# Cross-attention layer, alignment path, path-masked context and quantised feed-forward layer

A Trainium2 kernel in raw Bass, and a series of changes to it. Each change is traced through the code, then its result is given.

The kernel runs four phases over 32 batches: an attention layer, an alignment recurrence, a path trace and a last layer with quantised weights. In the attention phase each engine runs its own `iteration` over batches, software-pipelined so that one trip works on batches `i.off(2)` to `i.off(-2)`. Queries and keys are split into three bf16 parts in `qp` and `kp`, stored to DRAM, and reloaded as stacked rows of `qst[b.p]` and `kst[b.p]` so that one matmul sums six part products. Order between engines comes from counting semaphores such as `k_parts` and `s2_mm`, mostly waited for through `done`, which returns at once for a fixed count of zero or less. Many dependences inside the vector engine are held by `Chain`, which counts its ticks on one semaphore.

## The inputs

The reference program's inputs, by name, type and shape:

~~~text
x: float32 [32, 256, 256]
ctx_1024: float32 [32, 256, 256]
g_xattn: float32 [2]
g_ffn: float32 [2]
L0_xattn_wq: float32 [256, 256]
L0_xattn_wk: float32 [256, 256]
L0_xattn_wv: float32 [256, 256]
L0_xattn_wo: float32 [256, 256]
L0_ffn_fast_b: float32 [16, 16]
L0_ffn_w_fc: float32 [1024, 256]
L0_ffn_w_proj: float32 [256, 1024]
L0_ffn_u: float32 [1024, 16]
L0_ffn_v: float32 [16, 256]
L0_ffn_gate: float32 []
L1_ffn_w1: float32 [1024, 256]
L1_ffn_b1: float32 [1024]
L1_ffn_w2: float32 [256, 1024]
L1_ffn_b2: float32 [256]
~~~

## The kernel

This version passes the check below. Parts that the changes do not touch are left out, as marked.

~~~python
from contextlib import ExitStack
import numpy as np
import concourse.bass as bass
from concourse import mybir
F32 = mybir.dt.float32
BF16 = mybir.dt.bfloat16
I32 = mybir.dt.int32
ALU = mybir.AluOpType
ACT = mybir.ActivationFunctionType
AX = mybir.AxisListType
P = 128
NB, S, D = 32, 256, 256
NH, DH = 16, 16
F = 1024
RANK = 16
T = S // P
C = D // P
FT = F // P
EPS = 1e-5
BIG = 3.0e38
MAGIC = 12582912.0
RSQRT_SEED = float(0x5F3759DF)
HPG = 4
NG = NH // HPG
HW = P // HPG
NPAIR = 8
Q_PARTS = [0, 1, 0, 1, 2, 0]
K_PARTS = [0, 0, 1, 1, 0, 2]
MAXROW = DH * len(Q_PARTS)
ROWS = 16
NCH = S // ROWS
class Batch:
    def __init__(self, half, p):
        self.half, self.p = half, p
        self.n = 2 * half + p
    def off(self, k):
        k += self.p
        return Batch(self.half + k // 2, k % 2)
def done(eng, sem, count, most, tick=None):
    if isinstance(count, int):
        if count <= 0:
            return
        count = min(count, most)
        eng.wait_ge(sem, count)
        return
    eng.wait_ge(sem, count)
    if tick is not None:
        eng.sem_inc(tick, 1)
class Chain:
    def __init__(self, eng, sem):
        self.eng, self.sem, self.base, self.n = eng, sem, 0, 0
    def tick(self, ins):
        self.n += 1
        ins.then_inc(self.sem, 1)
    def link(self, ins):
        self.tick(ins)
        self.hold()
    def hold(self):
        self.eng.wait_ge(self.sem, self.base + self.n)
    def tick_event(self):
        self.n += 1
        self.eng.sem_inc(self.sem, 1)
def moments(v, ch, src, w, slot):
    for t in range(T):
        ch.tick(v.bn_stats(w["st"][:, T * slot + t, :], src[:, t, :]))
    ch.hold()
    ch.tick_event()
    for t in range(T):
        ch.tick(v.bn_aggr(w["mv"][:, T * slot + t, :], w["st"][:, T * slot + t, :]))
    ch.hold()
def norm_factors(v, ch, w, lo, hi):
    c = slice(T * lo, T * hi)
    ch.link(v.tensor_scalar(w["v"][:, c], w["mv"][:, c, 1], EPS, None, ALU.add))
    newton_rsqrt(v, ch, w["v"][:, c], w["y"][:, c], w["a"][:, c])
# ... lines 75 to 80 left out
def attention_phase(nc, io, scr):
    with ExitStack() as ctx:
        def sb(name, shape, dt=F32):
            return ctx.enter_context(nc.sbuf_tensor(name, shape, dt))
        def sem(name):
            return ctx.enter_context(nc.semaphore(name))
# ... lines 87 to 99 left out
        cD = [sb(f"cD{p}", [P, C, S]) for p in range(2)]
        qp, kp = sb("qp", [P, 3, C, S], BF16), sb("kp", [P, 3, C, S], BF16)
        qr, kr = sb("qr", [P, C, S]), sb("kr", [P, C, S])
        qst = [sb(f"qst{p}", [P, NH, S], BF16) for p in range(2)]
        kst = [sb(f"kst{p}", [P, NH, S], BF16) for p in range(2)]
        vw = [sb(f"vw{p}", [P, T, NH, HW]) for p in range(2)]
        nmax = sb("nmax", [P, 2 * NH])
# ... lines 107 to 119 left out
        junk = sb("junk", [P, D])
        wk_ = {"st": sb("ln_st", [P, 3 * T, 6]), "mv": sb("ln_mv", [P, 3 * T, 2]), "v": sb("ln_v", [P, 3 * T]),
               "y": sb("ln_y", [P, 3 * T]), "a": sb("ln_a", [P, 3 * T])}
        setup_weights(nc, io, dict(wqT=wqT, wkT=wkT, wvT=wvT, woT=woT, wfcT=wfcT, wprT=wprT, ident=ident,
                                   ones=ones, sel=sel, gates=gates, vw=vw, qst=qst, kst=kst))
        sc = [ctx.enter_context(nc.psum_tensor(f"sc{r}", [P, 4, S], F32)) for r in range(2)]
        oacc = ctx.enter_context(nc.psum_tensor("oacc", [P, 2, S], F32))
        wb = [ctx.enter_context(nc.psum_tensor(f"wb{r}", [P, 2, S], F32)) for r in range(3)]
        names = ["xhat_t", "ctx_t", "q_mm", "k_mm", "v_mm", "max_t", "sum_bc", "wo_mm", "xh2_t",
                 "fc_mm", "pr_mm", "y_t", "bb_mm", "ab_mm", "s1_mm", "s2_mm", "av_mm",
                 "xT_cp", "cT_cp", "qh_cp", "kh_cp", "vw_cp", "x2T_cp", "relu", "expd", "o_cp", "yT_cp", "bb_cp",
                 "dist", "aa_half", "aa_sum",
                 "ln1", "q_rem", "k_rem", "maxed", "max_split", "recip", "normed", "x1_res", "ln2", "x2_res", "ln3",
                 "d_part",
                 "q_parts_mid", "k_parts_mid", "q_parts", "k_parts", "squared", "y_sq", "maxrow_zero", "cD_cp",
                 "q_out", "k_out", "max_in", "x2_out", "d_out", "vchain", "sp_tick", "pool_tick"]
        e = {n: sem(n) for n in names}
        x_in = [sem(f"x_in{p}") for p in range(2)]
        c_in = [sem(f"c_in{p}") for p in range(2)]
        xr_in = [sem(f"xr_in{p}") for p in range(2)]
        q_in = [sem(f"q_in{p}") for p in range(2)]
        k_in = [sem(f"k_in{p}") for p in range(2)]
        NQ = len(Q_PARTS)
        FC_BANKS = (0, 1, 2, 0)
# ... lines 144 to 158 left out
                iteration(Batch(h, 1))
            if chain:
                assert chain.n - start == step
                chain.base = (NB // 2 - 4) * step
            for n in range(NB - 2, NB + 2):
                iteration(Batch(n // 2, n % 2))
        def there(b):
            return not isinstance(b.n, int) or 0 <= b.n < NB
        @block.sync
        def _(sp):
            def w(s, count, most=NB):
                done(sp, s, count, most, e["sp_tick"])
            def load_x_ctx(b):
                w(e["ln1"], b.n - 1)
                sp.dma_start(xin[b.p][:], x_d[b.n].rearrange(tok, p=P)).then_inc(x_in[b.p], 16)
                w(e["ctx_t"], b.n - 1)
                w(e["aa_sum"], b.n - 1)
                sp.dma_start(cin[b.p][:], c_d[b.n].rearrange(tok, p=P)).then_inc(c_in[b.p], 16)
            def load_res(b):
                w(e["x1_res"], b.n - 1)
                sp.dma_start(xres[b.p][:], x_d[b.n].rearrange(tok, p=P)).then_inc(xr_in[b.p], 16)
            def restack(b):
                for parts, made, out, dram, st, inn, order in (
                        (qp, "q_parts", "q_out", scr["q"], qst, q_in, Q_PARTS),
                        (kp, "k_parts", "k_out", scr["k"], kst, k_in, K_PARTS)):
                    w(e[made], b.n + 1)
                    w(inn[1 - b.p], 16 * NQ * (b.off(-1).half + 1), 16 * NQ * NB)
                    sp.dma_start(dram.rearrange("a (m p) t -> p (a m) t", p=P),
                                 parts[:].rearrange("p a m t -> p (a m) t")).then_inc(e[out], 16)
                for out, dram, st, inn, order in (("q_out", scr["q"], qst, q_in, Q_PARTS),
                                                  ("k_out", scr["k"], kst, k_in, K_PARTS)):
                    w(e["s2_mm"], NPAIR * (b.n - 1), NPAIR * NB)
                    w(e[out], 16 * (b.n + 1), 16 * NB)
                    for blk, part in enumerate(order):
                        sp.dma_start(st[b.p][DH * blk:DH * blk + DH, :, :],
                                     dram[part].rearrange("(h r) t -> r h t", r=DH)).then_inc(inn[b.p], 16)
            def max_rows(b):
                w(e["max_split"], b.n + 1)
                w(e["s1_mm"], NPAIR * (b.n + 1), NPAIR * NB)
                for part in range(2):
                    sp.dma_start(qst[b.p][MAXROW + part:MAXROW + part + 1, :, :].rearrange("o h (a t) -> o (h a) t", t=P),
                                 nsp[:, part:part + 1, :].rearrange("m o t -> m o t")).then_inc(e["max_in"], 16)
            def store_x2(b):
                w(e["x2_res"], b.n + 1)
                sp.dma_start(scr["x2"][b.n].rearrange(tok, p=P), x2[:]).then_inc(e["x2_out"], 16)
            def store_d(b):
                w(e["dist"], b.n + 1)
                sp.dma_start(scr["d"].rearrange("(t p) b s -> p t b s", p=P)[:, :, b.n, :], dd[:])\
                    .then_inc(e["d_out"], 16)
            load_x_ctx(Batch(0, 0))
            def iteration(i):
                if there(i.off(2)):
                    load_x_ctx(i.off(2))
                if there(i):
                    load_res(i)
                    max_rows(i)
                if there(i.off(-2)):
                    store_x2(i.off(-2))
                if there(i.off(1)):
                    restack(i.off(1))
                if there(i.off(-2)):
                    store_d(i.off(-2))
# ... lines 221 to 224 left out
        def _(pe):
            def w(s, count, most=NB):
                done(pe, e[s] if isinstance(s, str) else s, count, most)
            def transposes(dst, src):
                for c in range(C):
                    for t in range(T):
                        last = pe.transpose(dst[:, c, t * P:t * P + P], src[:, t, c * P:c * P + P], ident[:])
                return last
            def turn_x(b):
                w("ln1", b.n + 1)
                w("max_split", b.n)
                w("qh_cp", b.n), w("q_rem", b.n)
                transposes(wb[0], xhat).then_inc(e["xhat_t"], 1)
            def turn_ctx(b):
                w(c_in[b.p], 16 * (b.half + 1), 16 * NB)
                w("vw_cp", b.n), w("x1_res", b.n - 1)
                transposes(wb[1], cin[b.p]).then_inc(e["ctx_t"], 1)
# ... lines 242 to 247 left out
            def keys(b):
                w("cT_cp", b.n + 1)
                project(b, wkT, cT[b.p], 1, "k_mm")
            def queries(b):
                w("xT_cp", b.n + 1)
                project(b, wqT, xT, 0, "q_mm")
            def values_proj(b):
                w("kh_cp", b.n + 1), w("k_rem", b.n + 1)
                for t in range(T):
                    for c in range(C):
# ... lines 258 to 276 left out
            def scores1(b, c):
# ... lines 278 to 281 left out
                if c == 0:
                    w(q_in[b.p], 16 * NQ * (b.half + 1), 16 * NQ * NB)
                    w(k_in[b.p], 16 * NQ * (b.half + 1), 16 * NQ * NB)
                    w("maxrow_zero", b.n - 1)
                for u in range(4):
                    h, t = 2 * c + u // 2, u % 2
                    last = pe.matmul(sc[c % 2][:, u, :], qst[b.p][:, h, t * P:t * P + P], kst[b.p][:, h, :],
                                     start=True, stop=True)
                last.then_inc(e["s1_mm"], 1)
            def max_transpose(b):
                w("maxed", NPAIR * (b.n + 1), NPAIR * NB)
                w("relu", 4 * (b.n - 1), 4 * NB)
                w("qh_cp", b.n + 1), w("q_rem", b.n + 1)
                pe.transpose(wb[0][0:2 * NH, 0, 0:P], nmax[:], ident[:]).then_inc(e["max_t"], 1)
            def scores2(b, c):
# ... lines 297 to 302 left out
                for u in range(4):
                    h, t = 2 * c + u // 2, u % 2
                    last = pe.matmul(sc[c % 2][:, u, :], kst[b.p][:, h, t * P:t * P + P], qst[b.p][:, h, :],
                                     start=True, stop=True)
                last.then_inc(e["s2_mm"], 1)
# ... lines 308 to 318 left out
            def xh2_transposes(b):
                w("ln2", b.n + 1)
                w("x1_res", b.n + 1), w("vw_cp", b.n + 3)
                transposes(wb[1], xh2).then_inc(e["xh2_t"], 1)
            def fc(b, k):
                bank = FC_BANKS[k]
                if k == 0:
                    w("x2T_cp", b.n + 1)
                    w("d_part", b.n), w("max_split", b.n + 2)
                    w("qh_cp", b.n + 3), w("q_rem", b.n + 3)
                elif k == 1:
                    w("bb_cp", b.n)
# ... lines 331 to 349 left out
            def y_transposes(b):
                w("ln3", b.n + 1)
                w("qh_cp", b.n + 4), w("q_rem", b.n + 4)
                w("max_split", b.n + 3)
                transposes(wb[0], yn).then_inc(e["y_t"], 1)
# ... lines 355 to 367 left out
            def iteration(i):
                a, z, y = i.off(1), i.off(-1), i.off(-2)
                for k in range(4):
                    if there(y):
                        fc(y, k)
                    if there(i):
                        scores1(i, 2 * k)
                        scores1(i, 2 * k + 1)
                if there(z):
                    out_proj(z)
                if there(i):
                    max_transpose(i)
                if there(y):
                    proj(y, 0)
                if there(a):
                    turn_x(a)
                    turn_ctx(a)
                if there(y):
                    proj(y, 1)
                for c in range(NPAIR):
                    if there(i):
                        scores2(i, c)
                        if c % 2 == 1 and c >= 3:
                            values(i, (c - 3) // 2)
                    if there(a):
                        if c == 0:
                            keys(a)
                        if c == 2:
                            queries(a)
                        if c == 4:
                            values_proj(a)
                    if there(i) and c == 6:
                        sums(i, 0)
                if there(y):
                    y_transposes(y)
                if there(i):
                    values(i, NG - 1)
                if there(z):
                    xh2_transposes(z)
                if there(y):
                    products(y)
                    row_norms(y)
                if there(i):
                    sums(i, 1)
            run(iteration, pe)
        @block.scalar
        def _(act):
            def w(s, count, most=NB):
                done(act, e[s] if isinstance(s, str) else s, count, most)
            def copy_group(b, g):
                w("av_mm", NG * b.n + g + 1, NG * NB)
                w("normed", 2 * (b.n - 1) + g // 2 + 1, 2 * NB)
                act.activation(osb[:, g, :], oacc[:, g % 2, :], ACT.Copy).then_inc(e["o_cp"], 1)
            def xT_copy(b):
                w("xhat_t", b.n + 1), w("q_mm", b.n)
                act.activation(xT[:], wb[0][:], ACT.Copy).then_inc(e["xT_cp"], 1)
            def cT_copy(b):
                w("ctx_t", b.n + 1), w("cD_cp", b.n - 1), w("v_mm", b.n - 1)
                act.activation(cT[b.p][:], wb[1][:], ACT.Copy).then_inc(e["cT_cp"], 1)
            def kh_copy(b):
                w("k_mm", b.n + 1), w("k_out", 16 * b.n, 16 * NB)
                act.activation(kp[:, 0, :, :], wb[1][:], ACT.Copy).then_inc(e["kh_cp"], 1)
            def qh_copy(b):
                w("q_mm", b.n + 1), w("q_out", 16 * b.n, 16 * NB)
                act.activation(qp[:, 0, :, :], wb[0][:], ACT.Copy, scale=1.0 / 16).then_inc(e["qh_cp"], 1)
            def values_copy(b):
                w("v_mm", b.n + 1), w("av_mm", NG * (b.n - 1), NG * NB)
                for t in range(T):
                    last = act.activation(vw[b.p][:, t, :, 0:DH], wb[1][:, t, :].rearrange("p (h m) -> p h m", m=DH),
                                          ACT.Copy)
                last.then_inc(e["vw_cp"], 1)
            def ctx_squares(b):
                w("cD_cp", b.n - 1)
                for t in range(T):
                    if t:
                        act.wait_ge(e["aa_half"], b.n + 1)
                    ins = act.activation(junk[:], cin[b.p][:, t, :], ACT.Square, accum_out=aa[b.p][:, t:t + 1])
                    ins.then_inc(e["aa_half"] if t == 0 else e["aa_sum"], 1)
            def xh2_copy(b):
                w("xh2_t", b.n + 1), w("fc_mm", 4 * b.n, 4 * NB)
                act.activation(x2T[:], wb[1][:], ACT.Copy).then_inc(e["x2T_cp"], 1)
            def relu(b, k):
                w("fc_mm", 4 * b.n + k + 1, 4 * NB)
                w("squared", 4 * b.n + k - 1, 4 * NB)
                act.activation(rl[:, k % 2], wb[FC_BANKS[k]][:], ACT.Relu).then_inc(e["relu"], 1)
            def exps(b, c):
                w("s2_mm", NPAIR * b.n + c + 1, NPAIR * NB)
                w("av_mm", NG * b.n + c // 2 - 1, NG * NB)
                act.activation(pt[c % 4][:], sc[c % 2][:], ACT.Exp).then_inc(e["expd"], 1)
            def yT_copy(b):
                w("y_t", b.n + 1), w("ab_mm", b.n), w("y_sq", b.n)
                act.activation(yT[:], wb[0][:], ACT.Copy).then_inc(e["yT_cp"], 1)
            def bb_copy(b):
                w("bb_mm", b.n + 1), w("d_part", b.n)
                act.activation(bbs[:], wb[1][:, 0, :], ACT.Copy).then_inc(e["bb_cp"], 1)
            def distance(b):
                w("d_part", b.n + 1), w("d_out", 16 * b.n, 16 * NB), w("cD_cp", b.n + 1)
                for t in range(T):
                    last = act.activation(dd[:, t, :], dt_[:, t, :], ACT.Relu, bias=aaD[b.p][:, t:t + 1])
                last.then_inc(e["dist"], 1)
            def iteration(i):
                a, z, y = i.off(1), i.off(-1), i.off(-2)
                if there(y):
                    for k in range(4):
                        relu(y, k)
                if there(a):
                    xT_copy(a)
                    cT_copy(a)
                for c in range(NPAIR):
                    if there(i):
                        exps(i, c)
                        if c % 2 == 1 and c >= 3:
                            copy_group(i, (c - 3) // 2)
                    if there(a):
                        if c == 1:
                            kh_copy(a)
                        if c == 3:
                            qh_copy(a)
                        if c == 5:
                            values_copy(a)
                if there(y):
                    yT_copy(y)
                if there(z):
                    xh2_copy(z)
                if there(i):
                    copy_group(i, NG - 1)
                if there(y):
                    bb_copy(y)
                if there(a):
                    ctx_squares(a)
                if there(y):
                    distance(y)
            run(iteration, act)
        @block.vector
        def _(v):
            ch = Chain(v, e["vchain"])
            def w(s, count, most=NB):
                done(v, e[s] if isinstance(s, str) else s, count, most)
            def apply_norm(dst, src, s, slot):
                for t in range(T):
                    col = T * slot + t
                    last = v.tensor_scalar(dst[:, t, :], src[:, t, :], wk_["mv"][:, col, 0:1],
                                           wk_["y"][:, col:col + 1], ALU.subtract, ALU.mult)
                last.then_inc(e[s], 1)
            def x_moments(b):
                w(x_in[b.p], 16 * (b.half + 1), 16 * NB)
                moments(v, ch, xin[b.p], wk_, 0)
            def ln1(b):
                w("xhat_t", b.n)
                apply_norm(xhat, xin[b.p], "ln1", 0)
# ... lines 518 to 530 left out
            def ln2(b):
                w("xh2_t", b.n)
                apply_norm(xh2, x1[b.p], "ln2", 1)
            def k_remainder(b):
                w("k_mm", b.n + 1), w("kh_cp", b.n + 1), w("k_parts", b.n)
                v.tensor_tensor(kr[:], wb[1][:], kp[:, 0, :, :], ALU.subtract).then_inc(e["k_rem"], 1)
            def q_remainder(b):
                w("q_mm", b.n + 1), w("qh_cp", b.n + 1), w("q_parts", b.n)
                v.scalar_tensor_tensor(qr[:], wb[0][:], 1.0 / 16, qp[:, 0, :, :], ALU.mult, ALU.subtract)\
                    .then_inc(e["q_rem"], 1)
            def maxima(b, c):
                w("s1_mm", NPAIR * b.n + c + 1, NPAIR * NB)
                if c == 0:
                    w("max_t", b.n)
                v.tensor_reduce(nmax[:, 4 * c:4 * c + 4], sc[c % 2][:], AX.X, ALU.max, negate=True)\
                    .then_inc(e["maxed"], 1)
# ... lines 547 to 557 left out
            def ln3(b):
                w("y_t", b.n)
                apply_norm(yn, x2, "ln3", 2)
# ... lines 561 to 569 left out
            def iteration(i):
                a, nx, z, y = i.off(1), i.off(2), i.off(-1), i.off(-2)
                if there(i):
                    for c in range(NPAIR):
                        maxima(i, c)
                    split_max(i)
                slots = [k for k, b in enumerate((nx, z, y)) if there(b)]
                if there(z):
                    residual1(z)
                if there(nx):
                    x_moments(nx)
                if there(y):
                    residual2(y)
                if there(a):
                    k_remainder(a)
                if slots:
                    norm_factors(v, ch, wk_, slots[0], slots[-1] + 1)
                if there(y):
                    ln3(y)
                if there(a):
                    q_remainder(a)
                if there(z):
                    ln2(z)
                if there(nx):
                    ln1(nx)
                if there(y):
                    w("ln3", y.n + 1)
                if there(z):
                    w("ln2", z.n + 1)
                if there(nx):
                    w("ln1", nx.n + 1)
                if there(i):
                    normalise(i, 0)
                if there(y):
                    distance_part(y)
                if there(i):
                    normalise(i, 1)
            run(iteration, v, ch)
        @block.gpsimd
        def _(pool):
            def w(s, count, most=NB):
                done(pool, e[s], count, most, e["pool_tick"])
            def parts(b):
                for rem, made, r, pt_, out in (("k_rem", "k_parts", kr, kp, "k_out"), ("q_rem", "q_parts", qr, qp, "q_out")):
                    w(rem, b.n + 1), w(out, 16 * b.n, 16 * NB)
                    pool.tensor_copy(pt_[:, 1, :, :], r[:]).then_inc(e[made + "_mid"], 1)
                    w(made + "_mid", b.n + 1)
                    pool.tensor_tensor(pt_[:, 2, :, :], r[:], pt_[:, 1, :, :], ALU.subtract).then_inc(e[made], 1)
            def squares(b):
                for k in range(4):
                    w("relu", 4 * b.n + k + 1, 4 * NB)
                    if k == 0:
                        w("pr_mm", b.n)
                    pool.tensor_tensor(r2[:, 2 * k:2 * k + 2, :], rl[:, k % 2], rl[:, k % 2], ALU.mult)\
                        .then_inc(e["squared"], 1)
            def y_squares(b):
                w("yT_cp", b.n + 1), w("bb_mm", b.n)
                pool.tensor_tensor(ysq[:], yT[:], yT[:], ALU.mult).then_inc(e["y_sq"], 1)
            def zero_max_rows(b):
                w("s2_mm", NPAIR * (b.n + 1), NPAIR * NB)
                w("cD_cp", b.n + 1)
                pool.memset(qst[b.p][MAXROW:MAXROW + 2, :, :].bitcast(F32), 0.0).then_inc(e["maxrow_zero"], 1)
                w("maxrow_zero", b.n + 1)
            def keep_ctx(b):
                w("aa_sum", b.n + 1), w("dist", b.n - 1)
                pool.tensor_copy(aaD[b.p][:], aa[b.p][:])
                w("cT_cp", b.n + 1), w("ab_mm", b.n - 1)
                pool.tensor_copy(cD[b.p][:], cT[b.p][:]).then_inc(e["cD_cp"], 1)
            def iteration(i):
                a, z, y = i.off(1), i.off(-1), i.off(-2)
                if there(z):
                    keep_ctx(z)
                    zero_max_rows(z)
                if there(y):
                    squares(y)
                if there(a):
                    parts(a)
                if there(y):
                    y_squares(y)
            run(iteration, pool)
def setup_weights(nc, io, o):
    with ExitStack() as ctx:
        def sb(name, shape, dt=F32):
            return ctx.enter_context(nc.sbuf_tensor(name, shape, dt))
        def sem(name):
            return ctx.enter_context(nc.semaphore(name))
# ... lines 656 to 663 left out
        ps = [ctx.enter_context(nc.psum_tensor(f"su{r}", [P, 512], F32)) for r in range(4)]
# ... lines 665 to 668 left out
        NLOAD = 12
# ... lines 670 to 684 left out
        def _(pool):
# ... lines 686 to 690 left out
            for p in range(2):
                pc.link(pool.memset(o["vw"][p][:], 0.0))
                pc.link(pool.memset(o["qst"][p][MAXROW:P, :, :], 0.0))
                pc.link(pool.memset(o["kst"][p][MAXROW:P, :, :], 0.0))
            pc.link(pool.affine_select(out=o["ident"][:], in_=o["ident"][:], compare_op=ALU.not_equal, fill=1.0,
                                       base=0, pattern=[[-1, P]], channel_multiplier=1))
# ... lines 697 to 700 left out
            for p in range(2):
                pc.link(pool.memset(o["kst"][p][MAXROW:MAXROW + 2, :, :], 1.0))
                pc.link(pool.memset(o["vw"][p][:, :, :, DH:DH + 1], 1.0))
            pool.wait_ge(loaded, 16 * NLOAD)
# ... lines 705 to 707 left out
        def _(act):
            act.wait_ge(loaded, 16 * NLOAD)
            act.activation(o["gates"][:], gin[:, 0:4], ACT.Tanh).then_inc(tanhd, 1)
            act.wait_ge(tanhd, 1)
# ... lines 712 to 779 left out
def alignment_phase(nc, io, scr):
    with ExitStack() as ctx:
        def sb(name, shape, dt=F32):
            return ctx.enter_context(nc.sbuf_tensor(name, shape, dt))
        def sem(name):
            return ctx.enter_context(nc.semaphore(name))
# ... lines 786 to 791 left out
        block = ctx.enter_context(nc.Block())
        dram_d = scr["d"].rearrange("i b s -> b i s")
        @block.sync
        def _(sp):
            sp.dma_start(dist[0][:], dram_d[:, 0:ROWS, :]).then_inc(d_in[0], 16)
            sp.dma_start(dist[1][:], dram_d[:, ROWS:2 * ROWS, :]).then_inc(d_in[1], 16)
            sp.wait_ge(edge, 1)
            sp.dma_start(scr["r"][:, 0:1, :], cost[1][:, ROWS - 1:ROWS, :]).then_inc(v_out, 16)
            sp.wait_ge(v_out, 16)
            sp.sem_inc(edge, 1)
            def chunk(h, p, more):
                done(sp, costed, 2 * h + p + 1, NCH, tick)
                sp.dma_start(scr["r"][:, bass.ds((2 * h + p) * ROWS + 1, ROWS), :], cost[p][:]).then_inc(r_out[p], 16)
                if more:
                    sp.dma_start(dist[p][:], dram_d[:, bass.ds((2 * h + p + 2) * ROWS, ROWS), :]).then_inc(d_in[p], 16)
# ... lines 807 to 815 left out
            def chunk(h, p):
                act.wait_ge(d_in[p], 16 * (h + 1))
                act.activation(dist[p][:], dist[p][:], ACT.Sqrt).then_inc(rooted, 1)
# ... lines 819 to 849 left out
def path_phase(nc, io, scr, vin, vout):
    with ExitStack() as ctx:
        def sb(name, shape, dt=F32):
            return ctx.enter_context(nc.sbuf_tensor(name, shape, dt))
        def sem(name):
            return ctx.enter_context(nc.semaphore(name))
        W = S + 1
# ... lines 857 to 868 left out
        ps = [ctx.enter_context(nc.psum_tensor(f"pp{r}", [P, 512], F32)) for r in range(4)]
# ... lines 870 to 877 left out
        def _(sp):
            def load(n, h, p):
                sp.dma_start(cur[p][:], scr["r"][n, 1:S + 1, :].rearrange("(t p) s -> p t s", p=P)).then_inc(r_in[p], 16)
                sp.dma_start(prv[p][:], scr["r"][n, 0:S, :].rearrange("(t p) s -> p t s", p=P)).then_inc(r_in[p], 16)
            def store(n, h, p):
                done(sp, stepped, n + 1, NB, tick)
                sp.dma_start(scr["g"].rearrange("(t p) b s -> p t b s", p=P)[:, :, n, :], step[p][:]).then_inc(g_out[p], 16)
            load(0, 0, 0)
            load(1, 0, 1)
# ... lines 887 to 893 left out
            for p in range(2):
                sp.wait_ge(g_out[p], 16 * NB // 2)
            dram_g = scr["g"].rearrange("i b s -> b i s")
            def rows_in(k, p):
                sp.dma_start(rows[p][:], dram_g[:, bass.ds((NCH - 1 - k) * ROWS, ROWS), :]).then_inc(g_in[p], 16)
# ... lines 899 to 985 left out
def last_layer_phase(nc, io, scr, vin, vout, out):
    with ExitStack() as ctx:
        def sb(name, shape, dt=F32):
            return ctx.enter_context(nc.sbuf_tensor(name, shape, dt))
        def sem(name):
            return ctx.enter_context(nc.semaphore(name))
# ... lines 992 to 1003 left out
        xq, xqT = sb("xq", [P, T, D], BF16), sb("xqT", [P, C, S], BF16)
        st, mv = sb("st3", [P, T, 6]), sb("mv3", [P, T, 2])
        var, amax, y, tmp, q = (sb(n, [P, 2 * T]) for n in ("var4", "amax4", "y4", "tmp4", "q4"))
        back_ = [sb(f"back{p}", [P, 2 * T]) for p in range(2)]
# ... lines 1008 to 1015 left out
        pe_x = ctx.enter_context(nc.psum_tensor("pe_x", [P, T, D], F32))
        pt_x = ctx.enter_context(nc.psum_tensor("pt_x", [P, C, S], BF16))
        ph = [ctx.enter_context(nc.psum_tensor(f"ph{t}", [P, F], F32)) for t in range(T)]
        pt_h = ctx.enter_context(nc.psum_tensor("pt_h", [P, FT, P], BF16))
        po = ctx.enter_context(nc.psum_tensor("po", [P, T, D], F32))
# ... lines 1021 to 1029 left out
        def there(b):
            return not isinstance(b.n, int) or 0 <= b.n < NB
# ... lines 1032 to 1053 left out
        def _(sp):
            def w(s, count, most=NB):
                done(sp, s, count, most, e["tick_sp3"])
            def load(b):
                w(e["expand"], b.n - 1)
                w(e["x3_res"], b.n - 1)
                sp.dma_start(x2[b.p][:], scr["x2"][b.n].rearrange(tok, p=P)).then_inc(x_in[b.p], 16)
                sp.dma_start(cx[b.p][:], io["ctx_1024"][b.n].rearrange(tok, p=P)).then_inc(x_in[b.p], 16)
            def store(b):
                w(e["x4_res"], b.n + 1)
                sp.dma_start(out[b.n].rearrange(tok, p=P), xo[b.p][:]).then_inc(o_out[b.p], 16)
            load(Batch(0, 0))
            def iteration(i):
                if there(i.off(3)):
                    load(i.off(3))
                if there(i.off(-1)):
                    store(i.off(-1))
# ... lines 1071 to 1075 left out
            def w(s, count, most=NB):
                done(pe, e[s] if isinstance(s, str) else s, count, most)
# ... lines 1078 to 1111 left out
            def iteration(i):
                if there(i.off(2)):
                    expand(i.off(2))
                if there(i.off(1)):
                    hidden(i.off(1))
                if there(i):
                    output(i)
            run(iteration, pe)
        @block.scalar
        def _(act):
            def w(s, count, most=NB):
                done(act, e[s] if isinstance(s, str) else s, count, most)
# ... lines 1124 to 1131 left out
            def turn_x(b):
                w("x_scaled", b.n + 1), w("xq_t", b.n)
                act.activation(xq[:], xr[:], ACT.Copy, bias=-MAGIC).then_inc(e["x_round"], 1)
                w("xq_t", b.n + 1), w("h_mm", 2 * b.n, 2 * NB)
                act.activation(xqT[:], pt_x[:], ACT.Copy).then_inc(e["xqT_cp"], 1)
            def turn_h(b):
                for t in range(T):
                    w("hq_t", 2 * b.n + t + 1, 2 * NB), w("o_mm", b.n)
                    act.activation(hqT[t][:], pt_h[:], ACT.Copy).then_inc(e["hqT_cp"], 1)
            def iteration(i):
                if there(i):
                    activate(i)
                if there(i.off(1)):
                    turn_x(i.off(1))
                if there(i):
                    turn_h(i)
# ... lines 1148 to 1150 left out
            def w(s, count, most=NB):
                done(pool, e[s], count, most, e["tick_pool3"])
            def iteration(i):
                a = i.off(1)
                if there(a):
                    w("x3_res", a.n + 1), w("x4_res", a.n - 1)
                    for t in range(T):
                        last = pool.tensor_tensor(x3b[a.p][:, t, :], x3[:, t, :], b2[:], ALU.add)
                    last.then_inc(e["x3_bias"], 1)
                if there(i):
                    for t in range(T):
                        w("h_scaled", 2 * i.n + t + 1, 2 * NB), w("hq_t", 2 * i.n + t - 1, 2 * NB)
                        pool.tensor_scalar(hq[t][:], hr_[t][:], -MAGIC, 1.0, ALU.add, ALU.mult).then_inc(e["h_round"], 1)
            run(iteration, pool)
        @block.vector
        def _(v):
            ch = Chain(v, e["chain3"])
            def w(s, count, most=NB):
                done(v, e[s] if isinstance(s, str) else s, count, most)
            def path_mask(b):
                w("masked", b.n)
                for t in range(T):
                    ch.tick(v.tensor_scalar(before_[:, t, :], iota[:], vin[:, t, bass.ds(b.n, 1)], None, ALU.is_le))
                ch.hold()
                w("expand", b.n)
                for t in range(T):
                    last = v.scalar_tensor_tensor(mask[:, t, :], iota[:], vout[:, t, bass.ds(b.n, 1)],
                                                  before_[:, t, :], ALU.is_ge, ALU.mult)
                last.then_inc(e["masked"], 1)
            def bias(b):
                for t in range(T):
                    w("h_mm", 2 * b.n + t + 1, 2 * NB), w("gelu", 2 * b.n + t - 1, 2 * NB)
                    v.scalar_tensor_tensor(hb[t][:], ph[t][:], back_[b.p][:, t:t + 1], b1[:], ALU.mult, ALU.add)\
                        .then_inc(e["h_bias"], 1)
            def residual(b):
                w("expand", b.n + 1), w("x3_bias", b.n)
                v.scalar_tensor_tensor(x3[:], pe_x[:], gates[:, 1:2], x2[b.p][:], ALU.mult, ALU.add)\
                    .then_inc(e["x3_res"], 1)
                w("x3_res", b.n + 1)
                for t in range(T):
                    ch.tick(v.bn_stats(st[:, t, :], x3[:, t, :]))
                ch.hold()
                ch.tick_event()
                for t in range(T):
                    ch.tick(v.bn_aggr(mv[:, t, :], st[:, t, :]))
                ch.hold()
                for t in range(T):
                    ch.tick(v.tensor_scalar(xc[:, t, :], x3[:, t, :], mv[:, t, 0:1], None, ALU.subtract))
                ch.tick(v.tensor_scalar(var[:, 0:T], mv[:, :, 1], 1.0 + EPS, EPS * EPS, ALU.mult, ALU.add))
                ch.hold()
                ch.tick(v.tensor_reduce(amax[:, 0:T], xc[:], AX.X, ALU.max, apply_absolute_value=True))
            def maxima(b):
                for t in range(T):
                    w("gelu", 2 * b.n + t + 1, 2 * NB)
                    ch.tick(v.tensor_reduce(amax[:, T + t:T + t + 1], gl[t][:], AX.X, ALU.max, apply_absolute_value=True))
                w("squares", 2 * (b.n + 1), 2 * NB)
                ch.tick(v.tensor_scalar(var[:, T:2 * T], ssum[:], 1.0 / F, EPS, ALU.mult, ALU.add))
            def factors(lo, hi, to):
                ch.hold()
                newton_rsqrt(v, ch, var[:, lo:hi], y[:, lo:hi], tmp[:, lo:hi])
                ch.link(v.tensor_tensor(tmp[:, lo:hi], amax[:, lo:hi], y[:, lo:hi], ALU.mult))
                ch.link(v.tensor_scalar(tmp[:, lo:hi], tmp[:, lo:hi], 1e-5, 1.0 / 127, ALU.max, ALU.mult))
                ch.tick(v.reciprocal(q[:, lo:hi], tmp[:, lo:hi]))
                for cols, dst, k in ((slice(0, T), to[0], 0), (slice(T, 2 * T), to[1], 1)):
                    if dst is not None:
                        ch.tick(v.tensor_scalar(dst[:, cols], tmp[:, cols], wscale[:, k:k + 1], None, ALU.mult))
                ch.hold()
                ch.link(v.tensor_tensor(q[:, lo:hi], q[:, lo:hi], y[:, lo:hi], ALU.mult))
            def scale_x(b):
                w("x_round", b.n)
                for t in range(T):
                    last = v.tensor_scalar(xr[:, t, :], xc[:, t, :], q[:, t:t + 1], MAGIC, ALU.mult, ALU.add)
                last.then_inc(e["x_scaled"], 1)
            def scale_h(b):
                for t in range(T):
                    w("h_round", 2 * b.n + t - 1, 2 * NB)
                    v.tensor_scalar(hr_[t][:], gl[t][:], q[:, T + t:T + t + 1], MAGIC, ALU.mult, ALU.add)\
                        .then_inc(e["h_scaled"], 1)
            def output(b):
                w("x3_bias", b.n + 1), w(o_out[b.p], 16 * b.half, 16 * NB), w("o_mm", b.n + 1)
                for t in range(T):
                    last = v.scalar_tensor_tensor(xo[b.p][:, t, :], po[:, t, :], back_[b.p][:, T + t:T + t + 1],
                                                  x3b[b.p][:, t, :], ALU.mult, ALU.add)
                last.then_inc(e["x4_res"], 1)
            def iteration(i):
                a, z = i.off(1), i.off(-1)
                if there(i):
                    bias(i)
                if there(a):
                    residual(a)
                if there(i):
                    maxima(i)
                lo, hi = (0 if there(a) else T), (2 * T if there(i) else T)
                if lo < hi:
                    factors(lo, hi, (back_[a.p] if there(a) else None, back_[i.p] if there(i) else None))
                if there(a):
                    scale_x(a)
                if there(i):
                    scale_h(i)
                if there(z):
                    output(z)
                if there(i.off(3)):
                    path_mask(i.off(3))
            path_mask(Batch(0, 0))
            run(iteration, v, ch)
def setup_last_weights(nc, io, o):
    with ExitStack() as ctx:
        def sb(name, shape, dt=F32):
            return ctx.enter_context(nc.sbuf_tensor(name, shape, dt))
        def sem(name):
            return ctx.enter_context(nc.semaphore(name))
        w1, w2 = sb("w1", [P, FT, D]), sb("w2", [P, C, F])
        w1b, w2b = sb("w1b", [P, FT, D], BF16), sb("w2b", [P, C, F], BF16)
        gin, ones = sb("gin3", [P, 4]), sb("ones3", [P, P])
        part, scl, rsc = sb("part", [P, 2]), sb("scl3", [P, 2]), sb("rsc3", [P, 2])
        ps = [ctx.enter_context(nc.psum_tensor(f"sl{r}", [P, P], BF16)) for r in range(2)]
        tot = ctx.enter_context(nc.psum_tensor("tot", [P, 512], F32))
# ... lines 1268 to 1291 left out
        def _(act):
            act.wait_ge(loaded, 96)
            act.activation(o["gates"][:], gin[:], ACT.Tanh).then_inc(tanhd, 1)
            act.wait_ge(tanhd, 1)
# ... lines 1296 to 1330 left out
def build(nc, io, out):
    scr = {
        "q": nc.dram_tensor("q_parts_dram", (3, D, S), BF16).ap(),
        "k": nc.dram_tensor("k_parts_dram", (3, D, S), BF16).ap(),
        "x2": nc.dram_tensor("x2_dram", (NB, S, D), F32).ap(),
        "d": nc.dram_tensor("dist_dram", (S, NB, S), F32).ap(),
        "r": nc.dram_tensor("cost_dram", (NB, S + 1, S + 1), F32).ap(),
        "g": nc.dram_tensor("step_dram", (S, NB, S), F32).ap(),
    }
    attention_phase(nc, io, scr)
    with nc.sbuf_tensor("vin", [P, T, NB], F32) as vin, nc.sbuf_tensor("vout", [P, T, NB], F32) as vout:
        alignment_phase(nc, io, scr)
        path_phase(nc, io, scr, vin, vout)
        last_layer_phase(nc, io, scr, vin, vout, out)
_INS = ['x', 'ctx_1024', 'g_xattn', 'g_ffn', 'L0_xattn_wq', 'L0_xattn_wk', 'L0_xattn_wv', 'L0_xattn_wo',
        'L0_ffn_fast_b', 'L0_ffn_w_fc', 'L0_ffn_w_proj', 'L0_ffn_u', 'L0_ffn_v', 'L0_ffn_gate',
        'L1_ffn_w1', 'L1_ffn_b1', 'L1_ffn_w2', 'L1_ffn_b2']
def kernel(**inputs):
# ... lines 1349 to 1354 left out
    for name in _INS:
# ... lines 1356 to 1359 left out
        io[name] = nc.dram_tensor(f"in_{name}_dram", a.shape, _mybir.dt.from_np(a.dtype), kind="ExternalInput").ap()
    out = nc.dram_tensor("out_0_dram", (NB, S, D), F32, kind="ExternalOutput").ap()
# ... lines 1362 to 1365 left out
~~~

## The check

Each version is built for the chip and then run in the instruction-level simulator with its race detector on. The run must end, and the outputs must be finite and agree with the reference within bounds. A version can fail by a data race (a PSUM bank conflict among them), a semaphore race, a deadlock, NaN or inf, wrong values, a read of memory that it has not written, or a refusal by the build. The simulator fills memory that was never written with NaN and refuses most reads of bytes that still belong to an earlier tile.

## Change 1, to the kernel above

~~~diff
--- before.py
+++ after.py
@@ -179,14 +179,12 @@
                 sp.dma_start(xres[b.p][:], x_d[b.n].rearrange(tok, p=P)).then_inc(xr_in[b.p], 16)
             def restack(b):
                 for parts, made, out, dram, st, inn, order in (
-                        (qp, "q_parts", "q_out", scr["q"], qst, q_in, Q_PARTS),
-                        (kp, "k_parts", "k_out", scr["k"], kst, k_in, K_PARTS)):
+                        (kp, "k_parts", "k_out", scr["k"], kst, k_in, K_PARTS),
+                        (qp, "q_parts", "q_out", scr["q"], qst, q_in, Q_PARTS)):
                     w(e[made], b.n + 1)
                     w(inn[1 - b.p], 16 * NQ * (b.off(-1).half + 1), 16 * NQ * NB)
                     sp.dma_start(dram.rearrange("a (m p) t -> p (a m) t", p=P),
                                  parts[:].rearrange("p a m t -> p (a m) t")).then_inc(e[out], 16)
-                for out, dram, st, inn, order in (("q_out", scr["q"], qst, q_in, Q_PARTS),
-                                                  ("k_out", scr["k"], kst, k_in, K_PARTS)):
                     w(e["s2_mm"], NPAIR * (b.n - 1), NPAIR * NB)
                     w(e[out], 16 * (b.n + 1), 16 * NB)
                     for blk, part in enumerate(order):
@@ -430,6 +428,9 @@
             def qh_copy(b):
                 w("q_mm", b.n + 1), w("q_out", 16 * b.n, 16 * NB)
                 act.activation(qp[:, 0, :, :], wb[0][:], ACT.Copy, scale=1.0 / 16).then_inc(e["qh_cp"], 1)
+            def middle_part(b, rem, r, parts, s):
+                w(rem, b.n + 1)
+                act.activation(parts[:, 1, :, :], r[:], ACT.Copy).then_inc(e[s], 1)
             def values_copy(b):
                 w("v_mm", b.n + 1), w("av_mm", NG * (b.n - 1), NG * NB)
                 for t in range(T):
~~~

The change makes `restack` handle K before Q, issuing each operand's store and reloads before the next operand's store, and defines a scalar-engine function `middle_part`. Two things are to be checked: whether each reload from `scr["k"]` or `scr["q"]` starts only after that operand's store has landed by `k_out` or `q_out`, and whether no wait now ahead of the `qp` store depends on that store.

Each pass issues one store with `.then_inc(e[out], 16)`, where `out` is `k_out` in the first pass and `q_out` in the second. `restack` runs once per batch, so batch `b.n` brings each semaphore to 16 * (b.n + 1). The six reloads of a pass stand behind `w(e[out], 16 * (b.n + 1), 16 * NB)`. The Trainium skill's DMA page says that only the full increment of 16 shows that a DMA's data have landed, and that sharing a queue is no substitute for that wait. This wait therefore holds each reload behind its own store.

Four waits of K's pass now precede the `qp` store. `k_parts` comes from `parts`, which finishes K before Q and, besides `k_rem`, waits for earlier stores at `16 * b.n`, as does the `kh_copy` behind `k_rem`. `k_in[1 - b.p]` counts reloads of batch b.n - 1, issued in the previous call. `s2_mm` at `NPAIR * (b.n - 1)` covers batches through b.n - 2, whose Q was stored earlier. `k_out` needs the `kp` store alone. None depends on this batch's `qp` store. `middle_part` is not called in the scalar `iteration`, so the pool still writes part 1.

Verdict: it passes the check.

Result: the version passed the check.

## Change 2, on top of change 1

~~~diff
--- before.py
+++ after.py
@@ -482,8 +482,12 @@
                     if there(a):
                         if c == 1:
                             kh_copy(a)
+                        if c == 2:
+                            middle_part(a, "k_rem", kr, kp, "k_parts_mid")
                         if c == 3:
                             qh_copy(a)
+                        if c == 4:
+                            middle_part(a, "q_rem", qr, qp, "q_parts_mid")
                         if c == 5:
                             values_copy(a)
                 if there(y):
@@ -611,9 +615,7 @@
             def w(s, count, most=NB):
                 done(pool, e[s], count, most, e["pool_tick"])
             def parts(b):
-                for rem, made, r, pt_, out in (("k_rem", "k_parts", kr, kp, "k_out"), ("q_rem", "q_parts", qr, qp, "q_out")):
-                    w(rem, b.n + 1), w(out, 16 * b.n, 16 * NB)
-                    pool.tensor_copy(pt_[:, 1, :, :], r[:]).then_inc(e[made + "_mid"], 1)
+                for made, r, pt_ in (("k_parts", kr, kp), ("q_parts", qr, qp)):
                     w(made + "_mid", b.n + 1)
                     pool.tensor_tensor(pt_[:, 2, :, :], r[:], pt_[:, 1, :, :], ALU.subtract).then_inc(e[made], 1)
             def squares(b):
~~~

The change moves the copy into part 1 of `kp` and `qp` from the pool engine's `parts` to `middle_part` on the scalar engine. Two things are to be checked: whether `k_rem` and `q_rem` can arrive while the scalar engine waits between its `exps` calls, and whether `k_parts_mid` and `q_parts_mid` also order the pool's writes after the earlier stores counted by `k_out` and `q_out`.

`middle_part(a, "k_rem", kr, kp, "k_parts_mid")` follows `kh_copy(a)`, which waited for `k_mm`, and `exps(i, 2)`, which waited for `s2_mm`. On the PE, `out_proj(z)` and `proj(y, 1)` stand before `scores2(i, 0)`, and the Trainium skill's TensorE page has matmuls complete in program order. Their products therefore exist for `residual1(z)` and `residual2(y)`, which precede `k_remainder(a)`, as does `x_moments(nx)`, whose load the sync engine issues ahead of `max_rows(i)`. That function waits for `k_mm`, `kh_cp` and earlier batches' `k_parts`. Next come `norm_factors`, `ln3(y)` with `y_t` of earlier batches, and `q_remainder(a)`, whose `qh_cp` was given at `c == 3`, ahead of the wait at `c == 4`. Neither remainder needs work that the scalar engine has yet to issue.

`kh_copy` waits for `k_out` at `16 * b.n` before it raises `kh_cp`. `k_remainder` waits for that `kh_cp`, `middle_part` for `k_rem`, and the pool for `k_parts_mid` at `b.n + 1`, one increment per batch. The writes of parts 1 and 2 therefore follow the earlier stores. For Q the links are `q_out`, `qh_cp`, `q_rem` and `q_parts_mid`.

Verdict: it passes the check.

Result: the version passed the check.

## Change 3, on top of change 2

~~~diff
--- before.py
+++ after.py
@@ -179,8 +179,8 @@
                 sp.dma_start(xres[b.p][:], x_d[b.n].rearrange(tok, p=P)).then_inc(xr_in[b.p], 16)
             def restack(b):
                 for parts, made, out, dram, st, inn, order in (
-                        (kp, "k_parts", "k_out", scr["k"], kst, k_in, K_PARTS),
-                        (qp, "q_parts", "q_out", scr["q"], qst, q_in, Q_PARTS)):
+                        (qp, "q_parts", "q_out", scr["q"], qst, q_in, Q_PARTS),
+                        (kp, "k_parts", "k_out", scr["k"], kst, k_in, K_PARTS)):
                     w(e[made], b.n + 1)
                     w(inn[1 - b.p], 16 * NQ * (b.off(-1).half + 1), 16 * NQ * NB)
                     sp.dma_start(dram.rearrange("a (m p) t -> p (a m) t", p=P),
@@ -1189,6 +1189,7 @@
                 w("expand", b.n + 1), w("x3_bias", b.n)
                 v.scalar_tensor_tensor(x3[:], pe_x[:], gates[:, 1:2], x2[b.p][:], ALU.mult, ALU.add)\
                     .then_inc(e["x3_res"], 1)
+            def centre(b):
                 w("x3_res", b.n + 1)
                 for t in range(T):
                     ch.tick(v.bn_stats(st[:, t, :], x3[:, t, :]))
@@ -1237,10 +1238,12 @@
                 last.then_inc(e["x4_res"], 1)
             def iteration(i):
                 a, z = i.off(1), i.off(-1)
+                if there(a):
+                    residual(a)
                 if there(i):
                     bias(i)
                 if there(a):
-                    residual(a)
+                    centre(a)
                 if there(i):
                     maxima(i)
                 lo, hi = (0 if there(a) else T), (2 * T if there(i) else T)
~~~

The change puts Q before K in `restack`, splits `centre` off the last layer's `residual`, and runs `residual(a)` ahead of `bias(i)`. Two things are to be checked: whether every earlier reader of `x3` has finished when the earlier `residual` overwrites it, and whether the waits on `expand` and `x3_bias` can be met without the `bias(i)` that now follows.

`x3` is read by `bn_stats` and the `xc` subtraction in `centre`, and by the pool's add into `x3b`. Take a.n = i.n + 1. The reads of `centre(i)` are in the previous trip: both `bn_stats` are ticked ahead of one `ch.hold()`, and both subtractions ahead of the hold that follows the `var` write. The pool raises `x3_bias` once per batch, and `w("x3_bias", b.n)` demands batches 0 through i.n. The previous write of `x3` lies behind `centre`'s wait on `x3_res`. Every reader has finished before `residual(a)` writes.

The PE issues `expand(a)` in trip i - 1, ahead of `hidden(i)`, and `bias(i)` waits for that `hidden(i)` through `h_mm`; so `expand(a)` is upstream of `bias(i)`. The pool's add for batch i.n waits for `x3_res` from `residual(i)` and for `x4_res` at i.n - 1, reached by `output(z)` in vector trip i - 1. Neither needs `bias(i)`. `centre(a)` still precedes `factors`. In `restack` each pass keeps its own store and its own `out` wait, and Q's pass needs no `kp` store of this batch, since `kh_copy` and `qh_copy` ask `k_out` and `q_out` only for `16 * b.n`.

Verdict: it passes the check.

Result: the version passed the check.

## Change 4, to the kernel above

~~~diff
--- before.py
+++ after.py
@@ -185,8 +185,6 @@
                     w(inn[1 - b.p], 16 * NQ * (b.off(-1).half + 1), 16 * NQ * NB)
                     sp.dma_start(dram.rearrange("a (m p) t -> p (a m) t", p=P),
                                  parts[:].rearrange("p a m t -> p (a m) t")).then_inc(e[out], 16)
-                for out, dram, st, inn, order in (("q_out", scr["q"], qst, q_in, Q_PARTS),
-                                                  ("k_out", scr["k"], kst, k_in, K_PARTS)):
                     w(e["s2_mm"], NPAIR * (b.n - 1), NPAIR * NB)
                     w(e[out], 16 * (b.n + 1), 16 * NB)
                     for blk, part in enumerate(order):
~~~

The change merges the two loops of `restack`, so that Q is stored and its reloads are issued before K's store is issued. Two things are to be checked: whether the waits on `s2_mm` and `q_out` that now precede the `kp` store can be met without it, and whether each reload into `qst` or `kst` uses its own operand's `out`, `dram`, `st`, `inn` and `order`.

`restack(a)` runs in trip i with a.n = i.n + 1, so the wait after the `qp` store asks `s2_mm` for 8 * i.n, the scores of batches through i.n - 1. `max_rows(i)`, earlier in the trip, waited for `s1_mm` at 8 * (i.n + 1). The PE issues `scores1(i, 7)` after `scores2(i-1, 7)`, and the Trainium skill's TensorE page has matmuls complete in program order, so that count is already there. For batch 0 the count is -8 and `done` returns. `q_out` needs the `qp` store just issued. Its gate `q_parts` comes from `parts`, which waits for `k_out` only at `16 * b.n`. Neither wait needs this batch's `kp` store.

The remaining header binds seven names in each pass: `q_out`, `scr["q"]`, `qst`, `q_in`, `Q_PARTS` with `qp` and `q_parts`, then the K names with `kp`. Each pass waits for its own `out` and issues six reloads into rows 0 to 95, raising `inn[b.p]` by 96. `scores1` waits for `16 * NQ * (b.half + 1)`, 96 per batch of that parity, on both semaphores. Every reload therefore belongs to its own operand.

Verdict: it passes the check.

Result: the version passed the check.

## Change 5, to the kernel above

~~~diff
--- before.py
+++ after.py
@@ -1186,6 +1186,7 @@
                 w("expand", b.n + 1), w("x3_bias", b.n)
                 v.scalar_tensor_tensor(x3[:], pe_x[:], gates[:, 1:2], x2[b.p][:], ALU.mult, ALU.add)\
                     .then_inc(e["x3_res"], 1)
+            def centre(b):
                 w("x3_res", b.n + 1)
                 for t in range(T):
                     ch.tick(v.bn_stats(st[:, t, :], x3[:, t, :]))
~~~

The change ends the last layer's `residual` after its increment of `x3_res` and puts the statements that follow under a new function, `centre`. Two things are to be checked: whether `xc`, `var[:, 0:T]` and `amax[:, 0:T]` are written for each batch before `factors` and `scale_x` read them, and whether the count that `Chain` waits for on `chain3` matches the increments issued.

`centre` now holds both `bn_stats`, both `bn_aggr`, the `xc` subtractions and the writes of `var[:, 0:T]` and `amax[:, 0:T]`. The vector engine's `iteration` calls `bias`, `residual`, `maxima`, `factors`, `scale_x`, `scale_h`, `output` and `path_mask`, and not `centre`. `maxima` fills only columns T to 2 * T. In the first trip where `there(a)` holds, `lo` is 0, and `factors` hands `var[:, lo:hi]` to `newton_rsqrt` as its input. Columns 0 and 1 of `var4` have had no writer in this phase. Setup tensors such as `w1` and `ones3` live under their own `ExitStack`, so released bytes can lie under a later tensor, and the check refuses such a read. The unwritten `amax` and `xc` are further faults, met later in `factors` and in `scale_x`.

On `chain3`, `tick` and `tick_event` raise `n` together with an issued increment. The nine lost counts, 2 + 1 + 2 + 2 + 1 + 1, vanish from both sides, so `ch.hold()` lets the read proceed.

Verdict: it reads memory that it has not written, or goes out of bounds.

Result: the version read memory that it had not written, or went out of bounds.

~~~text
RuntimeError: Attempt to read data for sbuf tensor var4 (id: 142) accessed memory that's potentially conflicting with
  - ones3 (line 1260, 
~~~

## Change 6, on top of change 2

~~~diff
--- before.py
+++ after.py
@@ -185,6 +185,8 @@
                     w(inn[1 - b.p], 16 * NQ * (b.off(-1).half + 1), 16 * NQ * NB)
                     sp.dma_start(dram.rearrange("a (m p) t -> p (a m) t", p=P),
                                  parts[:].rearrange("p a m t -> p (a m) t")).then_inc(e[out], 16)
+                for out, dram, st, inn, order in (("q_out", scr["q"], qst, q_in, Q_PARTS),
+                                                  ("k_out", scr["k"], kst, k_in, K_PARTS)):
                     w(e["s2_mm"], NPAIR * (b.n - 1), NPAIR * NB)
                     w(e[out], 16 * (b.n + 1), 16 * NB)
                     for blk, part in enumerate(order):
~~~

The change splits `restack` into two loops again, storing `kp` and then `qp` before reloading `qst` and then `kst`. Two things are to be checked: whether the second loop's header rebinds every name that its waits and reloads use, and whether both stores can be issued, and `k_out` and `q_out` reached, without anything that depends on the reloads behind them.

The second header binds `out`, `dram`, `st`, `inn` and `order`. The statements under it use `e["s2_mm"]`, `e[out]`, `order`, `st[b.p]`, `dram[part]` and `inn[b.p]`; `parts` and `made` appear only in the first loop. The first pass pairs `q_out` with `scr["q"]`, `qst`, `q_in` and `Q_PARTS`, the second gives the K names. Nothing left over from the first loop is used, and each operand's six reloads stand behind its own count of `16 * (b.n + 1)`.

The first loop waits, for each operand, on `made` at `b.n + 1` and on `inn[1 - b.p]`. The latter counts reloads of batch b.n - 1, issued by the previous call. `k_parts` and `q_parts` come from the pool behind `middle_part(a, ...)`, in the same trip as `exps(i, c)`. Those use batch i.n = b.n - 1, whose rows were reloaded by the previous call and whose `max_rows(i)` is issued ahead of `restack`. `kh_copy` and `qh_copy` ask `k_out` and `q_out` only for `16 * b.n`. Both stores therefore go out with no help from this batch's reloads, and their completion alone meets the waits on `q_out` and `k_out`.

Verdict: it passes the check.

Result: the version passed the check.
